# A change to a kernel

A Trainium2 kernel in raw Bass. Each change is traced through the code before it is run; then its result is given, and at the end why.

## The inputs

From the reference program:

~~~python
kernel_name = 'mk_prb_d1_jaxref_r8_8cc22e'
~~~

The reference program's inputs, by name, type and shape:

~~~text
L0_attn_x: float32 [32, 256, 128]
L0_attn_Wq: float32 [128, 128]
L0_attn_Wk: float32 [128, 128]
L0_attn_Wv: float32 [128, 256]
L0_attn_Wg: float32 [128, 256]
L0_attn_Wgk: float32 [128, 4]
L0_attn_bgk: float32 [4]
L0_attn_Wo: float32 [256, 128]
L0_attn_gnorm_w: float32 [64]
L0_ffn_gate_w: float32 [128, 8]
L0_ffn_w1: float32 [8, 128, 512]
L0_ffn_b1: float32 [8, 512]
L0_ffn_w2: float32 [8, 512, 128]
L0_ffn_b2: float32 [8, 128]
~~~

## The kernel

This version passes the check below. Parts that the changes do not touch are left out, as marked.

~~~python
from contextlib import ExitStack
import concourse.bass as bass
from concourse import mybir
ALU = mybir.AluOpType
ACT = mybir.ActivationFunctionType
AX = mybir.AxisListType
F32 = mybir.dt.float32
BF16 = mybir.dt.bfloat16
I32 = mybir.dt.int32
F32R = mybir.dt.float32r
P = 128
LN_EPS = 1e-5
RMS_EPS = 1e-5
GATE_NORM = 16.0
def turn(i, j, d, n):
    return i + (j + d) // n, (j + d) % n
def inside(i, j, d, n):
    return not isinstance(i, int) or 0 <= i * 2 + j + d < n
class Chain:
    def __init__(self, eng, sem, per_step):
        self.eng, self.sem, self.per_step = eng, sem, per_step
    def begin(self, step):
        self.base, self.n = step * self.per_step, 0
    def up(self, ins):
        ins.then_inc(self.sem, 1)
        self.n += 1
    def wait(self):
        self.eng.wait_ge(self.sem, self.base + self.n)
    def end(self):
        assert self.n == self.per_step
def build_layer(nc, x, Wq, Wk, Wv, Wg, Wgk, bgk, Wo, gnorm_w, gate_w, w1, b1, w2, b2, out):
    SEQS, SEQ, D = x.shape
    TOKENS = SEQS * SEQ
    TILES = TOKENS // P
    H = Wgk.shape[1]
    DK = Wq.shape[1] // H
    DV = Wv.shape[1] // H
    HV = H * DV
    EXP, _, FF = w1.shape
# ... lines 40 to 45 left out
    HT = TILES // 2
    HC = HT * H
    LS = P // GT
    R = 8
    BLOCKS = TILES + EXP - 1
    TURNS = -(-BLOCKS // R)
    TAIL = BLOCKS - (TURNS - 1) * R
    ROWS = TURNS * R
    XW = D + 4
    CLEARS = 12
    BR = ROWS // CLEARS
    WB = FF + FC + D
    TE = TILES * EXP
    TH = TILES * H
    KC = TE // P
    BAND = (2 * KC - 1) * P
# ... lines 62 to 64 left out
    sorted_dram = nc.dram_tensor("sorted_rows", [ROWS * P, XW], F32).ap()
    gc_dram = nc.dram_tensor("decay_rows", [TH, P], F32).ap()
    eq_dram = nc.dram_tensor("decay_exp_rows", [TH, P], F32).ap()
    with ExitStack() as ctx:
        def sb(name, shape, dt=F32):
            return ctx.enter_context(nc.sbuf_tensor(name, shape, dt))
        def ps(name, shape):
            return ctx.enter_context(nc.psum_tensor(name, shape, F32))
        def sem(name):
            return ctx.enter_context(nc.semaphore(name))
# ... lines 75 to 80 left out
        before = sb("before", [P, P], BF16)
        onesb = sb("onesb", [P, P], BF16)
        band_i = sb("band_i", [P, BAND], I32)
        band = sb("band", [P, BAND], BF16)
        iota_i = sb("iota_i", [P, P], I32)
        iota_f = sb("iota_f", [P, P])
        ids = sb("ids", [P, TILES], I32)
# ... lines 88 to 91 left out
        headmask = sb("headmask", [P, HV])
# ... lines 93 to 106 left out
        xT_all = sb("xT_all", [P, SEQS, SEQ])
        w2_sb = xT_all[:, 0:EXP * FC * D // SEQ, :].rearrange("p s n -> p (s n)").rearrange("p (e c d) -> p e c d", c=FC, d=D)
        x_all = sb("x_all", [P, TILES, XW])
        stats = sb("stats", [P, TILES, 6])
        msum = sb("msum", [P, TILES])
        mdif = sb("mdif", [P, TILES])
        msq = sb("msq", [P, TILES])
        vpe = sb("vpe", [P, TILES])
        rstd = x_all[:, :, D + 2]
        lg = sb("lg", [P, TILES, NL])
        lmax = sb("lmax", [P, TILES])
        d_all = sb("d_all", [P, TILES, EXP])
        ex = sb("ex", [P, TILES, EXP])
# ... lines 120 to 128 left out
        e_k = sb("e_k", [P, TILES, H])
        gcT = sb("gcT", [P, 2, P])
        eqT = sb("eqT", [P, 2, P])
        val = sb("val", [P, TILES, EXP])
# ... lines 133 to 143 stand in the diff
        blank = sb("blank", [P, BR, XW])
        isge = sb("isge", [P, BLOCKS, EXP - 1])
        be_f = sb("be_f", [P, BLOCKS])
        be = sb("be", [P, BLOCKS], I32)
        x_hi = [sb(f"x_hi{j}", [P, SEQ], F32R) for j in range(2)]
# ... lines 149 to 153 left out
        qe = [sb(f"qe{j}", [P, P]) for j in range(2)]
        qk_sb = sb("qk_sb", [P, 2 * SEQ])
        kT = qk_sb[:, SEQ:2 * SEQ]
        v_sb = [sb(f"v_sb{j}", [P, 2, HV]) for j in range(2)]
        th = sb("th", [P, 2, HV])
        gate = [sb(f"gate{j}", [P, 2, HV]) for j in range(2)]
        kd = sb("kd", [P, H * DK])
        S_sb = sb("S_sb", [P, HV])
        pr = sb("pr", [P, 2, H * P])
# ... lines 163 to 167 left out
        on = sb("on", [P, 2, HV])
# ... lines 169 to 180 left out
        psKS = ps("psKS", [P, 512])
        psA = ps("psA", [P, 2, 512])
        psO = ps("psO", [P, 512])
        psT = ps("psT", [P, 512])
# ... lines 185 to 198 left out
        pool_consts = sem("pool_consts")
        dve_stats = sem("dve_stats")
        rstd_ready = sem("rstd_ready")
# ... lines 202 to 214 left out
        dve_route = sem("dve_route")
        act_decay = sem("act_decay")
        pe_decay = sem("pe_decay")
        ex_ready = sem("ex_ready")
        count_ready = sem("count_ready")
# ... lines 220 to 225 stand in the diff
        first_band = sem("first_band")
        band_made = sem("band_made")
        dve_late = sem("dve_late")
        wo_scaled = sem("wo_scaled")
        sort_cleared = sem("sort_cleared")
        placed = sem("placed")
# ... lines 232 to 238 left out
        s_ready = sem("s_ready")
        o_ready = sem("o_ready")
# ... lines 241 to 251 left out
        p_ready = sem("p_ready")
# ... lines 253 to 255 left out
        s_copied = sem("s_copied")
# ... lines 257 to 260 left out
        tick = sem("tick")
# ... lines 262 to 270 left out
        STATS_N = HT + 5
# ... lines 272 to 280 left out
        def _(sp):
# ... lines 282 to 320 left out
            def step(i, j):
                s = i * 2 + j
                if inside(i, j, 2, SEQS):
                    sp.wait_ge(qe_ready, s + 1)
                    load_eq(i + 1, j)
                if inside(i, j, -3, SEQS):
                    store_res(*turn(i, j, -3, 2))
                if inside(i, j, 2, SEQS):
                    sp.wait_ge(e_ready, s + 1)
                    load_gc(i + 1, j)
# ... lines 331 to 386 left out
        def _(pool):
            c = [0]
            def const(ins):
                ins.then_inc(pool_consts, 1)
                c[0] += 1
# ... lines 392 to 394 left out
            nc.gpsimd.affine_select(out=ident[:], in_=ident[:], pattern=[[1, P]], compare_op=ALU.is_equal,
                                    fill=0.0, base=0, channel_multiplier=-1).then_inc(first_consts, 1)
            nc.gpsimd.memset(centre[:], 1.0 - 1.0 / D).then_inc(first_consts, 1)
            pool.wait_ge(first_consts, 4)
            nc.gpsimd.affine_select(out=centre[:], in_=centre[:], pattern=[[1, P]], compare_op=ALU.is_equal,
                                    fill=-1.0 / D, base=0, channel_multiplier=-1).then_inc(first_consts, 1)
# ... lines 401 to 404 left out
            nc.gpsimd.memset(blank[:, :, D + 1:D + 2], float(TOKENS)).then_inc(blank_made, 1)
            const(nc.gpsimd.iota(band_i[:], pattern=[[1, BAND]], base=-(KC - 1) * P + BAND, channel_multiplier=-1))
            const(nc.gpsimd.memset(upto[:], 1.0 / GATE_NORM))
            const(nc.gpsimd.memset(sixteenth[:], 1.0 / GATE_NORM))
            const(nc.gpsimd.memset(neg_half_ident[:], -0.5))
            const(nc.gpsimd.memset(before[:], 1.0))
# ... lines 411 to 418 stand in the diff
            const(nc.gpsimd.affine_select(out=neg_half_ident[:], in_=neg_half_ident[:], pattern=[[1, P]], compare_op=ALU.is_equal,
# ... lines 420 to 425 stand in the diff
                const(nc.gpsimd.memset(qmask[h * DK:(h + 1) * DK, h % 2:h % 2 + 1], 1.0))
            pool.wait_ge(pool_consts, c[0])
# ... lines 428 to 434 stand in the diff
                pool.wait_ge(first_band, 1)
                nc.gpsimd.affine_select(out=band[:], in_=band[:], pattern=[[1, BAND]], compare_op=ALU.is_ge,
                                        fill=0.0, base=-(KC - 1) * P - 1, channel_multiplier=-1).then_inc(band_made, 1)
            def mask_dec(i, j):
                s = i * 2 + j
                pool.wait_ge(e_ready, s + 1)
                pool.sem_inc(tick, 1)
                nc.gpsimd.affine_select(out=E[j][:], in_=E[j][:], pattern=[[0, 2 * H], [1, P]], compare_op=ALU.is_ge,
                                        fill=0.0, base=0, channel_multiplier=-1).then_inc(e_masked, 1)
            def rms_step(i, j):
# ... lines 445 to 476 stand in the diff
                b = i * R + j
                pool.wait_ge(dve_y, (b + 1) * Y_N)
                pool.wait_ge(sidx_ready, b + 1)
                pool.sem_inc(tick, 1)
                nc.gpsimd.indirect_dma_start(out=out_rows, out_offset=bass.IndirectOffsetOnAxis(ap=sidx[j][:], axis=0),
                                             in_=yw[j][:], in_offset=None, bounds_check=TOKENS - 1, oob_is_err=False,
                                             compute_op=ALU.add).then_inc(scattered[j], 16)
# ... lines 484 to 495 left out
        def _(pe):
# ... lines 497 to 536 left out
            def decay_sums(a):
                pe.wait_ge(dve_route, ROUTE[f"g{a}"])
# ... lines 539 to 543 left out
                nc.tensor.matmul(psT[:, 0:P], lnv[:].rearrange("p t h -> p (t h)"), neg_half_ident[:], start=False, stop=True).then_inc(pe_decay, 1)
# ... lines 545 to 549 left out
            def transpose_b1():
                pe.wait_ge(small_loaded, SMALL * 16)
                pe.wait_ge(lg_copied, 2)
                nc.tensor.transpose(psT[:, 3 * P:3 * P + EXP * FC], b1_rows[:], ident[0:EXP * FC, 0:EXP * FC]).then_inc(b1_ps_ready, 1)
            oh = onehot[:].rearrange("p t e -> p (t e)")
            def count_tokens():
                pe.wait_ge(dve_route, ROUTE["onehot"])
                for a in range(KC):
                    last = nc.tensor.matmul(psT[:, 2 * P + a:2 * P + a + 1], oh[:, a * P:(a + 1) * P], onesb[:, 0:1], start=True, stop=True)
                last.then_inc(count_ready, 1)
            def count_totals():
# ... lines 561 to 576 stand in the diff
                pe.wait_ge(lo_ready, s + 1)
                parts = [(x_hi[j], w_hi), (x_hi[j], w_lo), (x_lo[j], w_hi)]
                if not (isinstance(i, int) and s == 0):
# ... lines 580 to 588 left out
            def proj_vg(i, j):
                s = i * 2 + j
                parts = [(x_hi[j], w_hi), (x_hi[j], w_lo), (x_lo[j], w_hi)]
                if not (isinstance(i, int) and s == 0):
# ... lines 593 to 595 left out
                    if not (isinstance(i, int) and s - 1 in BY_HALVES):
                        pe.wait_ge(p_ready, (s - 1) * 2 + 1)
# ... lines 598 to 601 left out
            def first_keys(i, j):
                s = i * 2 + j
                pe.wait_ge(qk_copied, s + 1)
                nc.tensor.transpose(psKS[:, 0:P], kT[:, 0:P], ident[:]).then_inc(k0_ready, 1)
            def scores(i, j):
# ... lines 607 to 612 stand in the diff
                        last = nc.tensor.matmul(ps_pair[h // 2][:, h % 2, k * P:(k + 1) * P], kT[rows_h, k * P:(k + 1) * P], qk_sb[rows_h, k * P:(k + 1) * P],
                                                start=True, stop=True)
                        if k == 1 and h % 2 == 1:
                            last.then_inc(a_ready, 1)
            def scores_by_halves(i, j):
                s = i * 2 + j
                if not (isinstance(i, int) and s == 0):
                    pe.wait_ge(p_ready, s * 2)
# ... lines 621 to 626 left out
                            last.then_inc(a_ready, 1)
            def state(i, j):
# ... lines 629 to 635 stand in the diff
                    pe.wait_ge(p_ready, (s + 1) * 2)
# ... lines 637 to 657 stand in the diff
                if not (isinstance(i, int) and s == 0):
                    pe.wait_ge(res_ready, s)
# ... lines 660 to 663 left out
            def project_out(i, j):
                s = i * 2 + j
                pe.wait_ge(oT_copied, s + 1)
                for k in range(2):
                    for a in range(2):
# ... lines 669 to 675 stand in the diff
                state(i, j)
                project_out(*turn(i, j, -2, 2))
# ... lines 678 to 683 stand in the diff
            pe.wait_ge(first_consts, 3)
            for a in range(8):
                nc.tensor.matmul(psT[:, 0:P], ident[:], ident[:], start=True, stop=True)
# ... lines 687 to 705 left out
            pe.wait_ge(pool_consts, POOL_CONSTS)
# ... lines 707 to 719 left out
            pe.wait_ge(dve_route, ROUTE["gdiff0"])
# ... lines 721 to 738 left out
            pe.wait_ge(dve_route, ROUTE["gdiff1"])
            transpose_on(0, 0)
# ... lines 741 to 748 stand in the diff
            last = SEQS // 2 - 1
            step(last, 0)
            psXT = [psQK, psKS]
            psY = [psA[:, 0, :], psA[:, 1, :]]
# ... lines 753 to 768 left out
            def layer2(i, j, e):
                b = i * R + j
                pe.wait_ge(gelu_done, b + 1)
                if isinstance(i, int) and b < 2:
                    pe.wait_ge(p_ready, SEQS * 2)
# ... lines 774 to 782 left out
            def block_step(i, j, back=True):
# ... lines 784 to 786 left out
                if not (isinstance(i, int) and i * R + j + 1 >= BLOCKS):
# ... lines 788 to 794 stand in the diff
            pe.wait_ge(qe_ready, SEQS)
# ... lines 796 to 819 left out
        def _(act):
# ... lines 821 to 846 left out
            def copy_lg(S):
                act.wait_ge(lg_ps_ready, S + 1)
                n = GT * GT
                nc.scalar.copy(lg[:, S * n:(S + 1) * n, :].rearrange("p (g k) n -> p g k n", k=GT),
                               psT[:].rearrange("p (k g n) -> p g k n", g=GT, n=LS)[:, :, :, 0:NL]).then_inc(lg_copied, 1)
            def log_var(a):
                act.wait_ge(dve_stats, (a + 1) * STATS_N)
                nc.scalar.activation(lnv[:], vpe[:, a * HT:(a + 1) * HT].unsqueeze(2).to_broadcast([P, HT, H]), ACT.Ln).then_inc(act_decay, 1)
            def inv_std(a):
                act.wait_ge(act_decay, a * DECAY_N + 1)
                nc.scalar.activation(rstd[:, a * HT:(a + 1) * HT], lnv[:, :, 0], ACT.Exp, scale=-0.5).then_inc(rstd_ready, 1)
            def log_gate(a):
                act.wait_ge(dve_route, ROUTE[f"az{a}"])
# ... lines 860 to 862 left out
            def decay_rows(a):
                act.wait_ge(pe_decay, [1, 4][a])
                nc.scalar.copy(gcT[:, a, :], psT[:, 0:P]).then_inc(act_decay, 1)
            def decay_exps(a):
                nc.scalar.activation(eqT[:, a, :], psT[:, 0:P], ACT.Exp).then_inc(act_decay, 1)
            def decay_keys(a):
                act.wait_ge(dve_route, ROUTE[f"gdiff{a}"])
                nc.scalar.activation(e_k[:, a * HT:(a + 1) * HT, :].rearrange("p t h -> p (t h)"), gdiff[:, a * HC:(a + 1) * HC], ACT.Exp).then_inc(act_decay, 1)
            def copy_b1():
# ... lines 872 to 878 stand in the diff
                s = i * 2 + j
                act.wait_ge(qk_ready, s + 1)
                if not (isinstance(i, int) and s == 0):
                    act.wait_ge(k0_ready, s)
                    act.wait_ge(a_ready, s * 2)
                if isinstance(i, int) and s in BY_HALVES:
                    for b in range(2):
                        nc.scalar.activation(qb[:, b, :], psQK[:, 0:SEQ], ACT.Identity, scale=qmask[:, b:b + 1])
                    nc.scalar.copy(kT, psQK[:, SEQ:2 * SEQ]).then_inc(qk_copied, 1)
# ... lines 888 to 898 left out
            def copy_v(i, j):
# ... lines 900 to 903 left out
                nc.scalar.copy(v_sb[j][:], psVG[:, :, 0:HV]).then_inc(v_copied, 1)
            def exp_dec(i, j):
                s = i * 2 + j
                act.wait_ge(gcB_loaded[j], (i + 1) * 16)
                if not (isinstance(i, int) and s < 2):
                    act.wait_ge(p_ready, (s - 1) * 2)
# ... lines 910 to 914 left out
            def square(i, j):
                s = i * 2 + j
                act.wait_ge(o_ready, s + 1)
                if not (isinstance(i, int) and s == 0):
                    act.wait_ge(dve_ms, (s - 1) * MS_N + 1)
                nc.scalar.activation(sq[:].rearrange("p k n -> p (k n)"), psO[:], ACT.Square).then_inc(sq_ready, 1)
            def copy_oT(i, j):
                s = i * 2 + j
                act.wait_ge(oT_ps_ready, s + 1)
                if not (isinstance(i, int) and s == 0):
                    act.wait_ge(wo_ready, s)
                nc.scalar.copy(oT[:].rearrange("p a t -> p (a t)"), psT[:]).then_inc(oT_copied, 1)
# ... lines 927 to 935 stand in the diff
                    copy_oT(*turn(i, j, -2, 2))
# ... lines 937 to 942 stand in the diff
            pad_wr()
            act.wait_ge(xT_copied, 1)
            split_hi(0, 0)
# ... lines 946 to 986 left out
            act.wait_ge(rstd_ready, 2)
# ... lines 988 to 994 left out
            split_hi(1, 1)
            copy_qk(1, 0)
            decay_keys(1)
# ... lines 998 to 1006 stand in the diff
            last = SEQS // 2 - 1
            for j in range(2):
                step(last, j)
            psXT = [psQK, psKS]
# ... lines 1011 to 1016 left out
            def gelu(i, j):
# ... lines 1018 to 1021 left out
                if isinstance(i, int) and b < 2:
                    act.wait_ge(*[(o_ready, SEQS - 1), (gate_ready, SEQS)][b])
# ... lines 1024 to 1050 left out
        def _(dve):
# ... lines 1052 to 1057 left out
            def variances(a):
                half = slice(a * HT, (a + 1) * HT)
# ... lines 1060 to 1074 left out
            def then(ins, name=None):
                c.up(ins)
                if name:
                    assert ROUTE[name] == c.n, (name, c.n)
                c.wait()
            def bc(ap, shape):
                return ap.to_broadcast(shape)
# ... lines 1082 to 1089 left out
            def decay_logits(a):
                half = slice(a * HT, (a + 1) * HT)
                dve.wait_ge(lg_copied, 2 * a + 2)
                dve.wait_ge(rstd_ready, a + 1)
# ... lines 1094 to 1106 left out
            def router_logits(a):
# ... lines 1108 to 1110 left out
                then(nc.vector.tensor_tensor(d, l, bc(m.unsqueeze(2), [P, HT, EXP]), ALU.subtract))
            def choose(a):
                t = a * HT
                v, m = val[:, t:t + HT, :], vmax[:, t:t + HT]
# ... lines 1115 to 1123 stand in the diff
                dve.wait_ge(band_step, 1)
# ... lines 1125 to 1177 stand in the diff
                s = i * 2 + j
                c_ms.begin(s)
                dve.wait_ge(sq_ready, s + 1)
                c_ms.up(nc.vector.tensor_reduce(ms[:], sq[:].rearrange("p k (h d) -> p (k h) d", d=DV), AX.X, ALU.add))
# ... lines 1182 to 1187 left out
            def take_q0():
                dve.wait_ge(qk_copied, 1)
                nc.vector.tensor_copy(qe[0][:], psQK[:, P:SEQ]).then_inc(q0_taken, 1)
            def scale_q0():
                dve.wait_ge(eqB_loaded[0], 16)
                dve.wait_ge(q0_taken, 1)
                nc.vector.tensor_tensor(qe[0][:], qe[0][:], eqB[0][:], ALU.mult).then_inc(qe_ready, 1)
            def scale_q(i, j):
                s = i * 2 + j
                dve.wait_ge(eqB_loaded[j], (i + 1) * 16)
                dve.wait_ge(qk_copied, s + 1)
                if not (isinstance(i, int) and s < 2):
                    dve.wait_ge(o_ready, s - 1)
                nc.vector.tensor_tensor(qe[j][:], psQK[:, P:SEQ], eqB[j][:], ALU.mult).then_inc(qe_ready, 1)
            def probs(i, j):
# ... lines 1203 to 1211 left out
                else:
                    for n, r in enumerate((1, 0)):
                        dve.wait_ge(a_ready, s * 2 + n + 1)
                        nc.vector.tensor_tensor(pr[:, r, :].rearrange("p (k b t) -> p b k t", k=2, b=2), ps_pair[r][:, :, 0:SEQ].rearrange("p b (k t) -> p b k t", k=2),
                                                E[j][:, :, r * SEQ:(r + 1) * SEQ].rearrange("p k (b t) -> p b k t", b=2), ALU.mult).then_inc(p_ready, 1)
            def decay_k(i, j):
                s = i * 2 + j
                dve.wait_ge(k0_ready, s + 1)
                nc.vector.tensor_tensor(kd[:].rearrange("p (h d) -> p h d", d=DK), psKS[:, 0:P].rearrange("p (h d) -> p h d", d=DK),
                                        bc(e_k[:, bass.ds(s * 2, 1), :].rearrange("p a h -> p (a h)").unsqueeze(2), [P, H, DK]), ALU.mult).then_inc(kd_ready, 1)
            def gated(i, j):
                s = i * 2 + j
                dve.wait_ge(sq_ready, s + 1)
                nc.vector.tensor_tensor(og[:].rearrange("p k n -> p (k n)"), psO[:], gate[j][:].rearrange("p k n -> p (k n)"), ALU.mult).then_inc(og_ready, 1)
            def normed(i, j):
                s = i * 2 + j
                dve.wait_ge(og_ready, s + 1)
                dve.wait_ge(rms_ready, s + 1)
                if not (isinstance(i, int) and s == 0):
                    dve.wait_ge(oT_ps_ready, s)
                nc.vector.tensor_tensor(on[:].rearrange("p k (h d) -> p (k h) d", d=DV), og[:].rearrange("p k (h d) -> p (k h) d", d=DV),
                                        bc(rms[:].unsqueeze(2), [P, 2 * H, DV]), ALU.mult).then_inc(dve_on, 1)
            def copy_state(i, j):
                s = i * 2 + j
# ... lines 1236 to 1242 stand in the diff
                dve.wait_ge(th_ready, s + 1)
                nc.vector.scalar_tensor_tensor(gate[j][:], th[:], 1.0, psVG[:, :, HV:2 * HV], ALU.add, ALU.mult).then_inc(gate_ready, 1)
            def residual(i, j):
                s = i * 2 + j
                dve.wait_ge(wo_ready, s + 1)
                if not (isinstance(i, int) and s < 2):
# ... lines 1249 to 1255 stand in the diff
                    decay_k(i, j)
                if aside:
                    aside()
                if inside(i, j, -1, SEQS):
                    mean_square(*turn(i, j, -1, 2))
                if inside(i, j, 2, SEQS):
                    split_lo(*turn(i, j, 2, 2))
                if inside(i, j, 0, SEQS):
# ... lines 1264 to 1279 stand in the diff
            statistics(2)
            statistics(3)
# ... lines 1282 to 1284 left out
            dve.wait_ge(pool_consts, POOL_CONSTS)
# ... lines 1286 to 1325 left out
            probs(0, 1)
            copy_state(0, 1)
# ... lines 1328 to 1341 stand in the diff
                for j in range(2):
                    step(i, j)
            last = SEQS // 2 - 1
            step(last, 0)
# ... lines 1346 to 1349 left out
            def copy_w(i, j, e):
                b = i * R + j
                if isinstance(i, int) and b < 4:
                    dve.wait_ge(*[(e_ready, SEQS - 1), (e_ready, SEQS), (p_ready, SEQS * 2 - 2), (p_ready, SEQS * 2)][b])
                else:
                    dve.wait_ge(gelu_done, b - 3)
                nc.vector.tensor_copy(wbuf[j % 4], w1b[:, bass.ds(e, 1), :].rearrange("p a n -> p (a n)")).then_inc(w_copied, 1)
            def norm_rows(i, j):
# ... lines 1358 to 1361 left out
                nc.vector.tensor_scalar(xgn[j % 4][:], xg[j][:, 0:D], xg[j][:, D + 2:D + 3], xg[j][:, D + 3:D + 4], ALU.mult, ALU.add).then_inc(xgn_ready, 1)
# ... lines 1363 to 1409 left out
            with dve.Fori(1, TURNS - 1) as i:
                e = expert_of(*turn(i, 0, 3, R))
                for j in range(R):
                    e = block_step(i, j, e)
# ... lines 1414 to 1424 stand in the diff
    import numpy as _np
    import concourse.bacc as _bacc
# ... lines 1427 to 1439 left out
~~~

## The check

Each version is built for the chip and then run in the instruction-level simulator with its race detector on. The run must end, and the outputs must be finite and agree with the reference within bounds. A version can fail by a data race, a semaphore race, a deadlock, NaN or inf, wrong values, a read of memory that it has not written, or a refusal by the build. The simulator fills memory that was never written with NaN and refuses most reads of bytes that still belong to an earlier tile. The race detector takes semaphore waits and drains, with what follows from them, as order. Queue order serves between TensorE's matmuls and transposes, except in the row-tile case below; on another engine it does not order a compute instruction's write after an earlier compute instruction's read, whatever the distance. It also counts as data races, when nothing orders them, two engines on one PSUM bank and 32-partition quadrant, reads included; two matmuls from different row tiles of one tiling mode into one bank and quadrant; and two Pool instructions in which different Q7 cores both read or both write the same 16 partitions, the cores being counted from each operand's start partition. A wait on an engine's compute instruction covers its earlier compute instructions. Most reads of SBUF or PSUM bytes last written under another tensor's name are refused, padding included.

## Change 1, to the kernel above

~~~diff
--- before.py
+++ after.py
@@ -133,11 +133,12 @@
         vmax = sb("vmax", [P, TILES])
         onehot = sb("onehot", [P, TILES, EXP], BF16)
         count = sb("count", [P, KC], BF16)
-        count_bc = sb("count_bc", [P, KC, P], BF16)
-        tot_i = sb("tot_i", [P, EXP], I32)
-        nb_i = sb("nb_i", [P, EXP], I32)
-        cb = [sb(f"cb{q}", [P, 2 * EXP]) for q in range(2)]
-        base = sb("base", [P, EXP])
+        tot_i = sb("tot_i", [EXP, P], I32)
+        nb_i = sb("nb_i", [EXP, P], I32)
+        nb = sb("nb", [EXP, P], BF16)
+        first_of = sb("first_of", [EXP, HT, EXP], BF16)
+        up_to_e = sb("up_to_e", [EXP, EXP], BF16)
+        ends = sb("ends", [P, EXP])
         slot_f = sb("slot_f", [P, TILES, EXP])
         pos = sb("pos", [P, TILES])
         pos_i = sb("pos_i", [P, TILES], I32)
@@ -220,6 +221,9 @@
         total_ready = sem("total_ready")
         slot_ready = sem("slot_ready")
         slot_read = sem("slot_read")
+        ends_ready = sem("ends_ready")
+        logits_scaled = sem("logits_scaled")
+        rows_made = sem("rows_made")
         blank_made = sem("blank_made")
         first_consts = sem("first_consts")
         band_step = sem("band_step")
@@ -411,8 +415,8 @@
             const(nc.gpsimd.memset(onesb[:], 1.0))
             const(nc.gpsimd.memset(headmask[:], 0.0))
             const(nc.gpsimd.memset(qmask[:], 0.0))
-            for q in range(2):
-                const(nc.gpsimd.memset(cb[q][:, 0:EXP], 0.0))
+            const(nc.gpsimd.memset(first_of[:], float(P)))
+            const(nc.gpsimd.memset(up_to_e[:], 1.0))
             pool.wait_ge(pool_consts, c[0])
             const(nc.gpsimd.affine_select(out=upto[:], in_=upto[:], pattern=[[1, P]], compare_op=ALU.is_ge,
                                           fill=0.0, base=0, channel_multiplier=-1))
@@ -420,6 +424,10 @@
                                           fill=0.0, base=0, channel_multiplier=-1))
             const(nc.gpsimd.affine_select(out=before[:], in_=before[:], pattern=[[1, P]], compare_op=ALU.is_ge,
                                           fill=0.0, base=-1, channel_multiplier=-1))
+            const(nc.gpsimd.affine_select(out=first_of[:], in_=first_of[:], pattern=[[0, HT], [1, EXP]], compare_op=ALU.is_ge,
+                                          fill=0.0, base=-1, channel_multiplier=-1))
+            const(nc.gpsimd.affine_select(out=up_to_e[:], in_=up_to_e[:], pattern=[[1, EXP]], compare_op=ALU.is_ge,
+                                          fill=0.0, base=0, channel_multiplier=-1))
             for h in range(H):
                 pool.wait_ge(pool_consts, c[0])
                 const(nc.gpsimd.memset(headmask[h * DK:(h + 1) * DK, h * DV:(h + 1) * DV], 1.0))
@@ -428,7 +436,10 @@
             const(nc.gpsimd.iota(iota_i[:], pattern=[[1, P]], base=0, channel_multiplier=0))
             const(nc.gpsimd.iota(ids[:], pattern=[[P, TILES]], base=0, channel_multiplier=1))
             const(nc.gpsimd.iota(rev_i[:], pattern=[[-1, EXP]], base=EXP, channel_multiplier=0))
+            pool.wait_ge(pool_consts, c[0])
+            const(nc.gpsimd.tensor_copy(iota_f[:], iota_i[:]))
             assert c[0] == POOL_CONSTS
+            nc.gpsimd.tensor_copy(x_all[:, :, D + 1], ids[:]).then_inc(rows_made, 1)
             pool.wait_ge(proj_loaded, 4 * 16)
             nc.gpsimd.tensor_scalar(wq_sb[:], wq_sb[:], float(DK) ** -0.5, None, ALU.mult).then_inc(wq_scaled, 1)
             def finish_band():
@@ -445,32 +456,43 @@
                 s = i * 2 + j
                 pool.wait_ge(dve_ms, (s + 1) * MS_N)
                 nc.gpsimd.tensor_tensor(rms[:], msn[:], neg_half[:, 0:2 * H], ALU.pow).then_inc(rms_ready, 1)
+            def row_terms():
+                pool.wait_ge(dve_stats, 2 * STATS_N)
+                pool.wait_ge(rstd_ready, 2)
+                nc.gpsimd.tensor_tensor(x_all[:, :, D + 3], msum[:], rstd[:], ALU.mult).then_inc(rows_made, 1)
+            def scale_logits():
+                pool.wait_ge(dve_route, ROUTE["onehot"])
+                nc.gpsimd.tensor_tensor(d_all[:], d_all[:], rstd[:].unsqueeze(2).to_broadcast([P, TILES, EXP]), ALU.mult).then_inc(logits_scaled, 1)
             def place_rows(t):
-                if t < TILES:
-                    pool.sem_inc(tick, 1)
-                    nc.gpsimd.indirect_dma_start(out=sorted_dram, out_offset=bass.IndirectOffsetOnAxis(ap=pos_i[:, t:t + 1], axis=0),
-                                                 in_=x_all[:, t, :], in_offset=None).then_inc(placed, 16)
+                pool.sem_inc(tick, 1)
+                nc.gpsimd.indirect_dma_start(out=sorted_dram, out_offset=bass.IndirectOffsetOnAxis(ap=pos_i[:, t:t + 1], axis=0),
+                                             in_=x_all[:, t, :], in_offset=None).then_inc(placed, 16)
             def step(s):
-                t = (s - PLACE_FROM) * 3
-                placing = s >= PLACE_FROM and t < TILES
+                t = placed_by(s - 1)
+                n = placed_by(s) - t
                 if s == 0:
                     mask_dec(0, 0)
+                    row_terms()
                 if s >= 1:
                     if s >= 2:
                         pool.wait_ge(dve_on, s - 1)
                     rms_step(*divmod(s - 1, 2))
+                if s == 1:
+                    scale_logits()
                 if s == 2:
                     finish_band()
                 if s == PLACE_FROM:
                     pool.wait_ge(dve_late, LATE)
+                    pool.wait_ge(rows_made, 2)
                     pool.wait_ge(sort_cleared, CLEARS * 16)
-                if placing:
+                if n:
                     place_rows(t)
                     place_rows(t + 1)
                 if s + 1 < SEQS:
                     mask_dec(*divmod(s + 1, 2))
-                if placing:
+                if n == 3:
                     place_rows(t + 2)
+            assert placed_by(SEQS) == TILES
             for s in range(SEQS + 1):
                 step(s)
             def scatter(i, j):
@@ -561,16 +583,21 @@
                 pe.wait_ge(dve_route, ROUTE["count"])
                 pe.wait_ge(band_made, 1)
                 for a in range(KC):
-                    last = nc.tensor.matmul(psT[:, 2 * P:2 * P + EXP], count_bc[:, a, :], band[:, BAND - EXP:BAND], start=(a == 0), stop=(a == KC - 1))
+                    last = nc.tensor.matmul(psT[0:EXP, 2 * P:3 * P], band[:, BAND - EXP:BAND], count[:, a:a + 1].to_broadcast([P, P]), start=(a == 0), stop=(a == KC - 1))
                 last.then_inc(total_ready, 1)
-            def slots(n):
-                at = slice(n * TE // 2, (n + 1) * TE // 2)
-                pe.wait_ge(dve_route, ROUTE["count"])
-                nc.tensor.matmul(psT[:, 2 * P:4 * P], before[:], oh[:, at], start=True, stop=False)
-                for a in range(KC):
-                    b = (KC - 1 - a) * P + n * TE // 2
-                    last = nc.tensor.matmul(psT[:, 2 * P:4 * P], count_bc[:, a, :], band[:, b:b + TE // 2], start=False, stop=(a == KC - 1))
-                last.then_inc(slot_ready, 1)
+            def block_ends():
+                pe.wait_ge(dve_route, ROUTE["nb"])
+                nc.tensor.matmul(psT[:, 2 * P:2 * P + EXP], nb[:], up_to_e[:], start=True, stop=True).then_inc(ends_ready, 1)
+            def slots():
+                pe.wait_ge(p_ready, (SLOTS_AT + 1) * 2)
+                for n in range(2):
+                    at = slice(n * TE // 2, (n + 1) * TE // 2)
+                    to = psA[:, n, SEQ:2 * SEQ]
+                    nc.tensor.matmul(to, before[:], oh[:, at], start=True, stop=False)
+                    for a in range(KC):
+                        b = (KC - 1 - a) * P + n * TE // 2
+                        nc.tensor.matmul(to, before[:], band[:, b:b + TE // 2], start=False, stop=False)
+                    nc.tensor.matmul(to, nb[:], first_of[:].rearrange("p t e -> p (t e)"), start=False, stop=True).then_inc(slot_ready, 1)
             def proj_qk(i, j):
                 s = i * 2 + j
                 pe.wait_ge(hi_ready, s + 1)
@@ -607,6 +634,8 @@
                 s = i * 2 + j
                 pe.wait_ge(p_ready, s * 2)
                 pe.wait_ge(gate_ready, s + 1)
+                if isinstance(i, int) and s == SLOTS_AT + 1:
+                    pe.wait_ge(slot_read, 2)
                 for k in range(2):
                     for h in HEADS_IN_TURN:
                         rows_h = slice(h * DK, (h + 1) * DK)
@@ -629,7 +658,10 @@
                 s = i * 2 + j
                 pe.wait_ge(kd_ready, s + 1)
                 pe.wait_ge(v_copied, s + 1)
-                nc.tensor.matmul(psKS[:, HV:2 * HV], kd[:], v_sb[j][:, 0, :], start=True, stop=True).then_inc(s_ready, 1)
+                for h in range(H):
+                    last = nc.tensor.matmul(psKS[h * DK:(h + 1) * DK, HV:HV + DV], kd[:, h * DK:(h + 1) * DK], v_sb[j][:, 0, h * DV:(h + 1) * DV],
+                                            start=True, stop=True)
+                last.then_inc(s_ready, 1)
             def own_half(i, j, k):
                 s = i * 2 + j
                 if k == 0:
@@ -637,21 +669,21 @@
                 for h in range(H):
                     for c in range(2):
                         t = k * SEQ + h % 2 * P + c * P // 2
-                        last = nc.tensor.matmul(psO[c * P // 2:(c + 1) * P // 2, k * HV + h * DV:k * HV + (h + 1) * DV], pr[:, h // 2, t:t + P // 2],
-                                                v_sb[j][:, k, h * DV:(h + 1) * DV], start=(k == 0 and h == 0), stop=(k == 1 and h == H - 1),
-                                                skip_group_check=True)
-                return last
+                        nc.tensor.matmul(psO[c * P // 2:(c + 1) * P // 2, k * HV + h * DV:k * HV + (h + 1) * DV], pr[:, h // 2, t:t + P // 2],
+                                         v_sb[j][:, k, h * DV:(h + 1) * DV], start=(k == 0 and h == 0), stop=False,
+                                         skip_group_check=True)
             def outputs(i, j):
                 s = i * 2 + j
                 if not (isinstance(i, int) and s == 0):
                     pe.wait_ge(og_ready, s)
                 own_half(i, j, 0)
+                own_half(i, j, 1)
                 pe.wait_ge(s_copied, s + 1)
                 pe.wait_ge(qe_ready, s + 1)
                 for c in range(2):
-                    nc.tensor.matmul(psO[c * P // 2:(c + 1) * P // 2, HV:2 * HV], qe[j][:, c * P // 2:(c + 1) * P // 2], S_sb[:],
-                                     start=False, stop=False, skip_group_check=True)
-                own_half(i, j, 1).then_inc(o_ready, 1)
+                    last = nc.tensor.matmul(psO[c * P // 2:(c + 1) * P // 2, HV:2 * HV], qe[j][:, c * P // 2:(c + 1) * P // 2], S_sb[:],
+                                            start=False, stop=(c == 1), skip_group_check=True)
+                last.then_inc(o_ready, 1)
             def transpose_on(i, j):
                 s = i * 2 + j
                 pe.wait_ge(dve_on, (s + 1))
@@ -669,7 +701,7 @@
                         last = nc.tensor.matmul(psT[:, k * D:(k + 1) * D], oT[:, 2 * k + a, :], wo_sb[:, a, :],
                                                 start=(a == 0), stop=(a == 1))
                 last.then_inc(wo_ready, 1)
-            def step(i, j, extra=None):
+            def step(i, j, extra=None, behind_vg=None):
                 first_keys(i, j)
                 proj_qk(*turn(i, j, 1, 2))
                 scores(i, j)
@@ -678,6 +710,8 @@
                 if extra:
                     extra()
                 proj_vg(*turn(i, j, 1, 2))
+                if behind_vg:
+                    behind_vg()
                 outputs(i, j)
                 transpose_on(*turn(i, j, -1, 2))
             xT_flat = xT_all[:].rearrange("p s n -> p (s n)")
@@ -741,8 +775,8 @@
             pe.wait_ge(wo_scaled, 2)
             step(1, 0, extra=count_tokens)
             step(1, 1, extra=count_totals)
-            step(2, 0, extra=lambda: slots(0))
-            step(2, 1, extra=lambda: slots(1))
+            step(2, 0, extra=block_ends, behind_vg=slots)
+            step(2, 1)
             with pe.Fori(3, SEQS // 2 - 1) as i:
                 for j in range(2):
                     step(i, j)
@@ -788,7 +822,7 @@
                     transpose_rows(*turn(i, j, 1, R))
                 if back:
                     layer2(*turn(i, j, -1, R), e)
-            pe.wait_ge(dve_late, LATE + 4)
+            pe.wait_ge(dve_late, LATE + 3)
             pe.wait_ge(w_loaded, W_LOADS * 16)
             first_keys(last, 1)
             scores_by_halves(last, 1)
@@ -872,7 +906,7 @@
                 act.wait_ge(pe_decay, 1)
                 nc.scalar.copy(w1b[:, :, FF:FF + FC], psT[:, 3 * P:3 * P + EXP * FC].rearrange("p (e c) -> p e c", c=FC)).then_inc(b1_copied, 1)
             def soft_exps():
-                act.wait_ge(dve_route, ROUTE["dr"])
+                act.wait_ge(logits_scaled, 1)
                 nc.scalar.activation(ex[:], d_all[:], ACT.Exp).then_inc(ex_ready, 1)
             ngcf = ngc[:].rearrange("p t h -> p (t h)")
             def copy_qk(i, j):
@@ -927,9 +961,7 @@
             def split_hi(i, j):
                 s = i * 2 + j
                 nc.scalar.copy(x_hi[j][:], xT_all[:, bass.ds(s, 1), :].rearrange("p a n -> p (a n)")).then_inc(hi_ready, 1)
-            def step(i, j):
-                if inside(i, j, 2, SEQS):
-                    split_hi(*turn(i, j, 2, 2))
+            def step(i, j, aside=None):
                 if inside(i, j, -1, SEQS):
                     square(*turn(i, j, -1, 2))
                 if inside(i, j, -2, SEQS):
@@ -937,6 +969,11 @@
                 if inside(i, j, 1, SEQS):
                     exp_dec(*turn(i, j, 1, 2))
                     copy_qk(*turn(i, j, 1, 2))
+                if inside(i, j, 2, SEQS):
+                    split_hi(*turn(i, j, 2, 2))
+                if aside:
+                    aside()
+                if inside(i, j, 1, SEQS):
                     tanh(*turn(i, j, 1, 2))
                     copy_v(*turn(i, j, 1, 2))
             copy_xT(0)
@@ -998,9 +1035,8 @@
             tanh(1, 0)
             copy_v(1, 0)
             exp_dec(1, 0)
-            step(1, 0)
+            step(1, 0, aside=soft_exps)
             step(1, 1)
-            soft_exps()
             with act.Fori(2, SEQS // 2 - 1) as i:
                 for j in range(2):
                     step(i, j)
@@ -1115,9 +1151,6 @@
                 then(nc.vector.scalar_tensor_tensor(v, d_all[:, t:t + HT, :], 0.0, bc(rev[:].unsqueeze(1), [P, HT, EXP]), ALU.is_equal, ALU.mult))
                 then(nc.vector.tensor_reduce(m, v, AX.X, ALU.max))
                 then(nc.vector.tensor_tensor(onehot[:, t:t + HT, :], v, bc(m.unsqueeze(2), [P, HT, EXP]), ALU.is_equal), "onehot" if a else None)
-            def scale_logits():
-                dve.wait_ge(rstd_ready, 2)
-                then(nc.vector.tensor_tensor(d_all[:], d_all[:], bc(rstd[:].unsqueeze(2), [P, TILES, EXP]), ALU.mult), "dr")
             def make_band():
                 dve.wait_ge(pool_consts, 1)
                 nc.vector.tensor_scalar(band_i[:], band_i[:], EXP - 1, None, ALU.bitwise_and).then_inc(band_step, 1)
@@ -1125,53 +1158,48 @@
                 nc.vector.tensor_scalar(band[:], band_i[:], 0, None, ALU.is_equal).then_inc(first_band, 1)
             def read_counts():
                 dve.wait_ge(count_ready, 1)
-                then(nc.vector.tensor_copy(count[:], psT[:, 2 * P:2 * P + KC]))
-            def spread_counts():
-                then(nc.vector.tensor_copy(count_bc[:], bc(count[:].unsqueeze(2), [P, KC, P])), "count")
+                then(nc.vector.tensor_copy(count[:], psT[:, 2 * P:2 * P + KC]), "count")
             def read_totals():
                 dve.wait_ge(total_ready, 1)
-                then(nc.vector.tensor_scalar(tot_i[:], psT[:, 2 * P:2 * P + EXP], float(P - 1), None, ALU.add))
-            def block_starts():
+                then(nc.vector.tensor_scalar(tot_i[:], psT[0:EXP, 2 * P:3 * P], float(P - 1), None, ALU.add))
+            def expert_blocks():
                 then(nc.vector.tensor_scalar(nb_i[:], tot_i[:], P.bit_length() - 1, None, ALU.arith_shift_right))
-                then(nc.vector.tensor_copy(cb[0][:, EXP:], nb_i[:]))
-                k, a = 1, 0
-                while k < EXP:
-                    then(nc.vector.tensor_tensor(cb[1 - a][:, EXP:], cb[a][:, EXP:], cb[a][:, EXP - k:2 * EXP - k], ALU.add))
-                    k, a = 2 * k, 1 - a
-                then(nc.vector.tensor_scalar(base[:], cb[a][:, EXP - 1:2 * EXP - 1], float(P), None, ALU.mult))
-                assert a == (EXP.bit_length() - 1) % 2
-            def read_slots(n):
-                half = slice(n * HT, (n + 1) * HT)
-                dve.wait_ge(slot_ready, n + 1)
-                nc.vector.tensor_tensor(slot_f[:, half, :], psT[:, 2 * P:4 * P].rearrange("p (t e) -> p t e", e=EXP),
-                                        bc(base[:].unsqueeze(1), [P, HT, EXP]), ALU.add).then_inc(slot_read, 1)
+                then(nc.vector.tensor_copy(nb[:], nb_i[:]), "nb")
+            def read_ends():
+                dve.wait_ge(ends_ready, 1)
+                then(nc.vector.tensor_copy(ends[:], psT[:, 2 * P:2 * P + EXP]))
+            def read_slots():
+                dve.wait_ge(slot_ready, 2)
+                for n in range(2):
+                    half = slice(n * HT, (n + 1) * HT)
+                    nc.vector.tensor_tensor(slot_f[:, half, :], psA[:, n, SEQ:2 * SEQ].rearrange("p (t e) -> p t e", e=EXP),
+                                            onehot[:, half, :], ALU.mult).then_inc(slot_read, 1)
             def positions():
                 dve.wait_ge(slot_read, 2)
-                then(nc.vector.tensor_tensor(slot_f[:], slot_f[:], onehot[:], ALU.mult))
                 then(nc.vector.tensor_reduce(pos[:], slot_f[:], AX.X, ALU.add), "all")
-            upto_e = cb[(EXP.bit_length() - 1) % 2][:, EXP:]
-            c_late = Chain(dve, dve_late, LATE + 4)
+            c_late = Chain(dve, dve_late, LATE + 3)
             c_late.begin(0)
             def late(ins):
                 c_late.up(ins)
                 c_late.wait()
-            def row_terms():
-                late(nc.vector.tensor_copy(x_all[:, :, D + 1], ids[:]))
-                late(nc.vector.scalar_tensor_tensor(x_all[:, :, D + 3], msum[:], -0.5, rstd[:], ALU.mult, ALU.mult))
-            def sort_data():
+            def sum_exps():
                 dve.wait_ge(ex_ready, 1)
                 late(nc.vector.tensor_reduce(sumex[:], ex[:], AX.X, ALU.add))
+            def weights():
                 late(nc.vector.reciprocal(x_all[:, :, D], sumex[:]))
+            def whole_positions():
+                positions()
                 late(nc.vector.tensor_copy(pos_i[:], pos[:]))
             def scale_wo():
                 dve.wait_ge(small_loaded, SMALL * 16)
                 for a in range(2):
                     nc.vector.tensor_scalar(wo_sb[:, a, :], wo_raw[:, a, :], gn_col[:, 0:1], float(DV) ** 0.5, ALU.mult, ALU.mult).then_inc(wo_scaled, 1)
+            def past_ends():
+                late(nc.vector.tensor_tensor(isge[:], bc(iota_f[:, 0:BLOCKS].unsqueeze(2), [P, BLOCKS, EXP - 1]),
+                                             bc(ends[:, 0:EXP - 1].unsqueeze(1), [P, BLOCKS, EXP - 1]), ALU.is_ge))
+            def count_past():
+                late(nc.vector.tensor_reduce(be_f[:], isge[:], AX.X, ALU.add))
             def block_experts():
-                late(nc.vector.tensor_copy(iota_f[:], iota_i[:]))
-                late(nc.vector.tensor_tensor(isge[:], bc(iota_f[:, 0:BLOCKS].unsqueeze(2), [P, BLOCKS, EXP - 1]),
-                                             bc(upto_e[:, 0:EXP - 1].unsqueeze(1), [P, BLOCKS, EXP - 1]), ALU.is_ge))
-                late(nc.vector.tensor_reduce(be_f[:], isge[:], AX.X, ALU.add))
                 late(nc.vector.tensor_copy(be[:], be_f[:]))
             c_ms = Chain(dve, dve_ms, MS_N)
             def mean_square(i, j):
@@ -1236,7 +1264,8 @@
                 dve.wait_ge(s_ready, s + 1)
                 if not (isinstance(i, int) and s == 0):
                     dve.wait_ge(o_ready, s)
-                nc.vector.tensor_tensor(S_sb[:], psKS[:, HV:2 * HV], headmask[:], ALU.mult).then_inc(s_copied, 1)
+                nc.vector.tensor_tensor(S_sb[:].rearrange("p (h d) -> p h d", d=DV), bc(psKS[:, HV:HV + DV].unsqueeze(1), [P, H, DV]),
+                                        headmask[:].rearrange("p (h d) -> p h d", d=DV), ALU.mult).then_inc(s_copied, 1)
             def make_gate(i, j):
                 s = i * 2 + j
                 dve.wait_ge(v_copied, s + 1)
@@ -1249,7 +1278,7 @@
                     dve.wait_ge(res_stored[j], i * 16)
                 nc.vector.tensor_tensor(res[j][:], psT[:, 0:2 * D].rearrange("p (k d) -> p k d", d=D), x_all[:, bass.ds(s * 2, 2), 0:D],
                                         ALU.add).then_inc(res_ready, 1)
-            def step(i, j, aside=None, read=None):
+            def step(i, j, aside=None, read=None, behind=None):
                 s = i * 2 + j
                 if inside(i, j, 0, SEQS):
                     make_gate(i, j)
@@ -1264,16 +1293,18 @@
                     probs(i, j)
                 if inside(i, j, -1, SEQS):
                     gated(*turn(i, j, -1, 2))
+                if inside(i, j, 1, SEQS):
+                    scale_q(*turn(i, j, 1, 2))
+                if inside(i, j, -1, SEQS):
+                    normed(*turn(i, j, -1, 2))
                 if inside(i, j, 0, SEQS):
                     copy_state(i, j)
-                if inside(i, j, -1, SEQS):
-                    normed(*turn(i, j, -1, 2))
-                if inside(i, j, 1, SEQS):
-                    scale_q(*turn(i, j, 1, 2))
                 if read:
                     read()
                 if inside(i, j, -2, SEQS):
                     residual(*turn(i, j, -2, 2))
+                if behind:
+                    behind()
             statistics(0)
             statistics(1)
             make_band()
@@ -1328,14 +1359,14 @@
             scale_q(1, 0)
             normed(0, 0)
             split_lo(1, 1)
-            step(1, 0, aside=scale_logits, read=read_counts)
-            step(1, 1, aside=spread_counts, read=read_totals)
+            step(1, 0, read=read_counts)
+            step(1, 1, aside=sum_exps, read=read_totals, behind=expert_blocks)
             dve.wait_ge(act_decay, 2 * DECAY_N)
-            step(2, 0, aside=block_starts, read=lambda: read_slots(0))
-            step(2, 1, aside=row_terms, read=lambda: read_slots(1))
-            step(3, 0, aside=positions)
-            step(3, 1, aside=sort_data)
-            step(4, 0, aside=block_experts)
+            step(2, 0, aside=weights, read=read_ends, behind=read_slots)
+            step(2, 1, aside=whole_positions)
+            step(3, 0, behind=past_ends)
+            step(3, 1, behind=count_past)
+            step(4, 0, behind=block_experts)
             step(4, 1)
             c_late.end()
             with dve.Fori(5, SEQS // 2 - 1) as i:
@@ -1414,11 +1445,17 @@
             e = expert_of(TURNS - 1, 3)
             for j in range(TAIL):
                 e = block_step(TURNS - 1, j, e)
-POOL_CONSTS = 24
-LATE = 5
+POOL_CONSTS = 27
+LATE = 3
 SMALL = 5
-PLACE_FROM = 7
-ROUTE = {"az0": 4, "g0": 5, "gdiff0": 7, "az1": 15, "g1": 18, "onehot": 21, "gdiff1": 23, "dr": 24, "count": 26, "all": 35}
+SLOTS_AT = 4
+PLACE_FROM, PLACE_TO = 5, 29
+def placed_by(s):
+    n = 0
+    for k in range(PLACE_FROM, min(s, PLACE_TO) + 1):
+        n += 3 if k % 2 == 0 or k >= PLACE_TO - 2 else 2
+    return n
+ROUTE = {"az0": 4, "g0": 5, "gdiff0": 7, "az1": 15, "g1": 18, "onehot": 21, "gdiff1": 23, "count": 24, "nb": 27, "all": 29}
 _INS = ["L0_attn_x", "L0_attn_Wq", "L0_attn_Wk", "L0_attn_Wv", "L0_attn_Wg", "L0_attn_Wgk", "L0_attn_bgk", "L0_attn_Wo",
         "L0_attn_gnorm_w", "L0_ffn_gate_w", "L0_ffn_w1", "L0_ffn_b1", "L0_ffn_w2", "L0_ffn_b2"]
 def kernel(**inputs):
~~~

### Trace

1. Hunk by hunk.
- Tiles: `count_bc`, `cb`, `base` go; `tot_i`, `nb_i` become `[EXP, P]`; `nb`, `first_of`, `up_to_e`, `ends` are new.
- Semaphores: `ends_ready`, `logits_scaled`, `rows_made`.
- Pool constants: `first_of`, `up_to_e`, `iota_f`, and column D+1 of `x_all`.
- Pool: `row_terms` and `scale_logits` move here; the placing schedule changes.
- PE: totals go to `psT[0:EXP, 2P:3P]`, `block_ends` to `psT`, `slots` to `psA[:, n, SEQ:2*SEQ]`; `scores` gains a `slot_read` wait; `state` becomes four products; the order inside `outputs` changes; the asides move.
- ACT: `soft_exps` waits on `logits_scaled`; `split_hi` moves.
- DVE: routing chain, `copy_state`, step order.
- Constants: `POOL_CONSTS`, `LATE`, `ROUTE`, `placed_by`.

2. Sizes. `psT[:, 2 * P:4 * P]` took `TE // 2` columns, so TE = 512. `slots` uses `SEQ:2 * SEQ` for the same width, so SEQ = 256. `placed_by`: even k from 6 to 28 give 12·3 = 36; odd k from 5 to 25 give 11·2 = 22; k = 27 and 29 give 6. The total is 64, and `assert placed_by(SEQS) == TILES` then fits TILES = 64, EXP = 8, KC = 4, HT = 32, SEQS = 32.

3. Do the counters agree? Pool: 24 − 2 (`cb`) + 2 memsets + 2 selects + 1 copy = 27, as in `POOL_CONSTS = 27`. Route: `gdiff1` 23, count 24, totals 25, `nb_i` 26, `nb` 27, ends 28, `pos` 29, all matching. Late: sum, reciprocal, `pos_i` make 3; `isge`, `be_f`, `be` make 6 = LATE + 3. All agree.

4. Are the new constants written before use? `first_of` keeps 128 where e − 1 − p ≥ 0, so where e > p; `up_to_e` keeps e ≥ p. The selects follow `pool.wait_ge(pool_consts, c[0])`, and PE waits for `POOL_CONSTS` in its prologue. `nb` is bf16 with small integers, so exact. `ends` is an inclusive sum of blocks, which is what the `is_ge` comparison needs. `iota_f` is copied after a wait over the iotas. These hold.

5. Does the new PSUM use collide? `slots` starts with `pe.wait_ge(p_ready, (SLOTS_AT + 1) * 2)`, that is 10: both `probs` parts of s = 4 are complete, so DVE has left the `psA` banks. The next scores, s = 5, meet `pe.wait_ge(slot_read, 2)`. Both DVE reads end before PE writes there again. Each bank's first product has `start=True`, so old has_written bits are cleared. `psT`: `block_ends` follows `project_out`; `read_ends` precedes `residual` on DVE, and the printed later PE writes depend on `res_ready`. No conflict appears.

6. Deadlock in step s = 4? PE: scores, state, project_out(2), `block_ends` (needs `nb`, made behind DVE step 3), proj_vg, slots, outputs. DVE: probs, gated, scale_q, normed, copy_state, `read_ends`, residual(2), `read_slots`. Each DVE wait on PE is met by an earlier PE item, and `slots` needs only probs of s = 4. Pool: `scale_logits` at step 1 needs the one-hot from the prologue; ACT waits for it during step 2, and DVE reads `ex` in step 3. Pool step 5 needs `dve_late` 3, reached in the aside of DVE step 5. No cycle.

7. `state` and `outputs`. Four products land at partitions h·DK with DV columns; `copy_state` broadcasts those over H and the head mask keeps the diagonal blocks, the same result as before. In `outputs`, the first product of each 64-partition half starts the bank; the k = 1 products find clear bits and overwrite, and the state product then adds. This agrees with the Trainium skill's PSUM page on first_mm.

8. Are the slot numbers still right? A token's slot is its rank inside its tile, plus same-expert tokens of earlier tiles, plus the expert's first row. The removed line was `matmul(psT[:, 2 * P:4 * P], count_bc[:, a, :], band[...])`: the stationary operand was the per-(tile, expert) count, identical in every column. The new line is `nc.tensor.matmul(to, before[:], band[:, b:b + TE // 2], start=False, stop=False)`. `before` keeps 1 where m − 1 − p ≥ 0, a constant strict triangle. Nothing in `slots` reads `count`; its only printed PE read is now in `count_totals`.

9. Real numbers for step 8. The stationary operand is transposed, so output row m receives the sum over p < m of `band[p, n]`. For m = 0 that sum is 0, and so is the `before`·`oh` term. Hence token 0 of every one of the 64 tiles gets exactly 128 × (blocks of earlier experts), its expert's first row. With 8 experts, those 64 tokens occupy at most 8 rows, so at least 56 records are overwritten whatever the data. For m = 127 the term is a number of earlier (tile, expert) entries, not of tokens, and collisions continue there.

10. Does this end out of bounds? The rank is at most 127. The band sum over four chunks is at most 63. The base is at most 128·70 = 8960. The sum is 9150, and ROWS·P = 72·128 = 9216. The slots are finite integers inside `sorted_dram`. Lost tokens never appear in a gathered row, so their expert output is never added to `out`. That is finite and wrong.

11. Could the collisions be reported as a race instead? Several `place_rows` DMAs are in flight with no wait between them, and they now hit the same rows. The Trainium skill's DMA page says DMAs on one queue are not ordered. The passing version also issued them without waits, but to distinct rows; whether the detector follows the indirect rows is not visible. It remains a possibility.

12. `row_terms`. The old line was `msum * -0.5 * rstd` into column D+3; the new one is `tensor_tensor(x_all[:, :, D + 3], msum[:], rstd[:], ALU.mult)`. `norm_rows` still computes x·rstd + column D+3, and the unmarked code making `msum` is unchanged. The additive term thus loses its −0.5: where the passing code adds −mean·rstd, this adds +2·mean·rstd. The lines computing `msum` are left out, but the factor cannot be in both versions. A second wrong value, independent of step 8.

13. Weighing. Synchronisation, counters and PSUM use close. Two arithmetic faults stand: `before` in place of the counts in `slots`, certain to drop tokens, and the missing −0.5. The run should end with finite outputs that disagree with the reference; a reported race between colliding row scatters is the lesser alternative.

Verdict before the run: it gives wrong values (chance of passing: 2 in 100).

### Result

The version failed with a data race.

~~~text
RaceCondition: Single-core race (core 0)
WRITE(sorted_rows) without proper synchronization with prior op WRITE(sorted_rows) that updates placed to 16, but this WRITE only waited on placed >= 0. Both are SDMA packets (numbered per (queue, engine) ring, over the whole run, in the order their producers registered them): prior is packet #0 on SWDGE queue 0 (qPoolDynamic) engine 0; current is packet #1 on SWDGE queue 0 (qPoolDynamic) engine 0: same ring (engine 0), but no packet from #0 up to (not including) #1 carries DMB or WB, and a bit on the later packet itself orders nothing before it. Remedy: DMB or WB on the earlier packet (or one [cut]
Prior Instruction I-863 :  PL DMACopy out=[dt.float32@sorted_rows_set:[[132, 9216], [1, 132]]] in=[dt.float32@x_all_set:[[8448, 128], [1, 132]], dt.int32@pos_i_set:[[64, 128], [1, 1]], R[Pool_last_index_861]] queue=qPoolDynamic mode=Copy oob_is_err=True cce_op=AluOpType.bypass single_packet=False ant_dge_precooked=False  update:S[placed]+=16
Current Instruction I-867 :  PL DMACopy out=[dt.float32@sorted_rows_set:[[132, 9216], [1, 132]]] in=[dt.float32@x_all_set+132:[[8448, 128], [1, 132]], dt.int32@pos_i_set+1:[[64, 128], [1, 1]], R[Pool_last_index_865]] queue=qPoolDynamic mode=Copy oob_is_err=True cce_op=AluOpType.bypass single_packet=False ant_dge_precooked=False  update:S[placed]+=16
~~~

## Trying a fix

Steps 8, 9 and 11 found it: I-863 and I-867 scatter columns 0 and 1 of pos_i into sorted_rows, packets #0 and #1, with no wait on placed. The stationary must be count again, broadcast. Step 12's lost -0.5 needs mending too. The message is cut.

~~~diff
--- before.py
+++ after.py
@@ -460,5 +460,7 @@
                 pool.wait_ge(dve_stats, 2 * STATS_N)
                 pool.wait_ge(rstd_ready, 2)
-                nc.gpsimd.tensor_tensor(x_all[:, :, D + 3], msum[:], rstd[:], ALU.mult).then_inc(rows_made, 1)
+                nc.gpsimd.tensor_scalar(x_all[:, :, D + 3], msum[:], -0.5, None, ALU.mult).then_inc(rows_made, 1)
+                pool.wait_ge(rows_made, 2)
+                nc.gpsimd.tensor_tensor(x_all[:, :, D + 3], x_all[:, :, D + 3], rstd[:], ALU.mult).then_inc(rows_made, 1)
             def scale_logits():
                 pool.wait_ge(dve_route, ROUTE["onehot"])
@@ -484,5 +486,5 @@
                 if s == PLACE_FROM:
                     pool.wait_ge(dve_late, LATE)
-                    pool.wait_ge(rows_made, 2)
+                    pool.wait_ge(rows_made, 3)
                     pool.wait_ge(sort_cleared, CLEARS * 16)
                 if n:
@@ -597,5 +599,5 @@
                     for a in range(KC):
                         b = (KC - 1 - a) * P + n * TE // 2
-                        nc.tensor.matmul(to, before[:], band[:, b:b + TE // 2], start=False, stop=False)
+                        nc.tensor.matmul(to, count[:, a:a + 1].to_broadcast([P, P]), band[:, b:b + TE // 2], start=False, stop=False)
                     nc.tensor.matmul(to, nb[:], first_of[:].rearrange("p t e -> p (t e)"), start=False, stop=True).then_inc(slot_ready, 1)
             def proj_qk(i, j):
~~~

Each token again gets its rank, the earlier tiles' counts and its expert's first row, so the scatters hit distinct rows, as in the passing version. PE already waited for count in count_totals. The row term becomes -0.5 * msum * rstd; rows_made now reaches 3, with a wait between the two Pool products. Risks are a refused zero-step stationary operand, or a factor applied in a left-out line. Both seem small. Chance of passing: 84 in 100.

The patched version passed the check.

The run confirms that the three edits together pass; the patched version was not run on a chip. The broadcast of `count` cures the fault: the scatters stay without waits between them and get distinct rows. The -0.5 hunk was not tested alone, so that a missing factor would fail the check is not proven. It adds one Pool product and one wait on `rows_made`; nothing of the change is given up.

## Why change 1 failed

The deciding rule is from the message and the Trainium skill's DMA page: a write after an earlier write is not ordered by the queue, even on one ring, and here no barrier or semaphore wait stood between the two scatters. Before the change only distinct slots protected the scatters of `place_rows`, which had no such wait either.

A chip would give a wrong output too (not run): one of two records is lost whichever lands last, so a token loses its expert output.

The trace in hindsight. Steps 8 and 9 found the cause; step 11 stopped short, and the ranking in step 13 went wrong. Step 11 said "whether the detector follows the indirect rows is not visible". The printed text narrows it: the passing kernel already issues `place_rows(t)` and `place_rows(t + 1)` back to back into `sorted_dram` with no wait, and passes. A detector taking the whole tensor would have refused it. So either rows are resolved, and colliding rows are then flagged, or indirect writes are not checked at all. The result shows the first, which should have been ranked above wrong values. The race is met during the run, before any output is compared.

Step 9 worked out token 0 across 64 tiles and only touched on m = 127. Tiles 0 and 1, the first two scatters, would have shown the clash at once: for tile 1 the wrong term is at most 1, so its slots for an expert restart at the expert's base or one above.

Step 12's missing −0.5 is a second fault by the printed lines, and the patched version restores the factor. The failing run stopped before it could show it, and no run tested it alone. The counts of steps 2, 3 and 10 recount correctly; 9216 agrees with the message.

To carry over. When a change alters the arithmetic of scatter indices and the scatters are issued without waits between them, check that the rows stay distinct over all the DMAs that no wait separates, not only over neighbouring ones: a repeated row is an unordered write, and here it was reported before any output was compared.
